# A change to a kernel

A Trainium2 kernel in raw Bass. Each change is traced through the code before it is run; then its result is given, and at the end why.

## The inputs

From the reference program:

~~~python
kernel_name = 'mk_vit_tower_d1_tok_img768_r4_505d01'
~~~

The reference program's inputs, by name, type and shape:

~~~text
x: float32 [32, 3, 96, 96]
L0_tok_stem_w: float32 [96, 3, 4, 4]
L0_tok_stem_b: float32 [96]
L0_tok_bn1_g: float32 [96]
L0_tok_bn1_b: float32 [96]
L0_tok_bn1_m: float32 [96]
L0_tok_bn1_v: float32 [96]
L0_tok_off_w: float32 [32, 96, 4, 4]
L0_tok_off_b: float32 [32]
L0_tok_dcn_w: float32 [192, 96, 4, 4]
L0_tok_dcn_b: float32 [192]
L0_tok_bn2_g: float32 [192]
L0_tok_bn2_b: float32 [192]
L0_tok_bn2_m: float32 [192]
L0_tok_bn2_v: float32 [192]
L0_attn_W_qkv: float32 [192, 576]
L0_attn_W_proj: float32 [192, 192]
L0_attn_b_proj: float32 [192]
L0_attn_gamma: float32 [192]
L0_attn_beta: float32 [192]
L0_attn_random_features: float32 [64, 16]
L0_ffn_Wg: float32 [3, 192]
L0_ffn_W1: float32 [3, 192, 768]
L0_ffn_b1: float32 [3, 768]
L0_ffn_W2: float32 [3, 768, 192]
L0_ffn_b2: float32 [3, 192]
~~~

## The kernel

This version passes the check below. Parts that the changes do not touch are left out, as marked.

~~~python
from contextlib import ExitStack
import numpy as np
import concourse.bass as bass
from concourse import mybir
F32 = mybir.dt.float32
I32 = mybir.dt.int32
ALU = mybir.AluOpType
ACT = mybir.ActivationFunctionType
AX = mybir.AxisListType
IMAGES, CIN, SIDE = 32, 3, 96
STRIDE = 4
C1, C2 = 96, 192
GRID = SIDE // STRIDE
OUT_SIDE = GRID // STRIDE
STEM_K = CIN * STRIDE * STRIDE
STEM_ROWS = 64 + STEM_K
TOK_IMG = OUT_SIDE * OUT_SIDE
TAPS = STRIDE * STRIDE
GROUP = 8
GROUPS = IMAGES // GROUP
SUB = GROUP // 2
ROWS = SUB * GRID
TOK = GROUP * TOK_IMG
SUBTOK = TOK // 2
COLS = TOK * TAPS // 128
FULL = TOK // 128
REST = TOK - 128 * FULL
BATCH = 4
BATCHES = COLS // BATCH
SLOTS = 6
CHUNKS = BATCH * C1 // 128
QUADS = TAPS // BATCH
CELL = 4 * C1
PIXEL = 2 * C1
PAD = GRID
HEADS, DH, M = 12, 16, 64
PAIRS = HEADS // 2
QK = 2 * C2 // 128
QUAD = 32
VW = DH + 1
EXPERTS, FF = 3, 768
FCH = FF // 128
TILES = ((0, 108), (108, 108), (216, 72))
TT = 108
ROWTILES = ((0, 128), (128, 128), (256, 32))
SPREAD = 128 * (FULL + 1)
ADDS = ((0, 0), (0, 1), (0, 2), (1, 2), (1, 1), (1, 0), (2, 2), (2, 0), (2, 1))
WIDE = 128
PART = C2 - WIDE
SLOPE = 0.01
EPS = 1e-5
def root_factors():
    lead = 0.27375925
    scale = lead ** 0.25
    factors = ((-0.90371225, 1.70764180), (-4.24306449, 5.26800198))
    return scale, *((b * scale, c * scale * scale) for b, c in factors)
ROOT = root_factors()
def tables():
    p = np.arange(128)[:, None]
    col = np.arange(COLS)[None, :]
    full = col < FULL * TAPS
    tok = np.where(full, 128 * (col // TAPS) + p, 128 * FULL + p % 32)
    tap = np.where(full, BATCH * (col % BATCH) + col % TAPS // BATCH, 4 * (col - FULL * TAPS) + p // 32)
    py, px = tok % TOK_IMG // OUT_SIDE, tok % OUT_SIDE
    point = np.stack([STRIDE * py + tap // STRIDE, STRIDE * px + tap % STRIDE], 2)
    row = PAD + tok // TOK_IMG * GRID * GRID
    r = np.arange(128)[:, None]
    c = np.arange(2 * M)[None, :]
    same_head = (r % 32) // DH == c // M
    head = np.concatenate([1.0 * same_head, -0.5 * same_head], 1)
    t = np.arange(TT)
    spread_tok = np.concatenate([np.arange(TOK), np.tile(np.arange(128 * FULL, TOK), QUADS - 1)])
    spread = spread_tok[None, :] // TOK_IMG == np.arange(GROUP)[:, None]
    f = np.float32
    return {
        "ident": np.eye(128, dtype=f),
        "point": point.reshape(128, 2 * COLS).astype(f),
        "row": row.astype(f),
        "head": head.astype(f),
        "own": (t[:, None] // TOK_IMG == np.arange(3)[None, :]).astype(f),
        "spread": spread.astype(f),
        "fold": (p % 32 == np.arange(32)[None, :]).astype(f),
    }
def build(nc, a, out):
    a = dict(a)
# ... lines 86 to 88 left out
    with ExitStack() as ctx:
# ... lines 90 to 113 left out
        w_up_rest = sb("w_up_rest", [128, EXPERTS, FCH // 2, 128])
        w_down = sb("w_down", [128, EXPERTS, FCH, C2])
        b_up = sb("b_up", [128, EXPERTS * FCH])
# ... lines 117 to 150 left out
        bup_nat = qk[0:EXPERTS * FCH, 2, 0:128]
# ... lines 152 to 174 left out
        hid = sb("hid", [128, 2, FCH, TOK])
# ... lines 176 to 191 left out
        banks = ctx.enter_context(nc.psum_tensor("bank", [128, 8, 512], F32))
# ... lines 193 to 198 left out
        bn_ready, bn_chain, feat_ready = sem("bn_ready"), sem("bn_chain"), sem("feat_ready")
        x_in, x_second, x_ready, xr_zeroed = sem("x_in"), sem("x_second"), sem("x_ready"), sem("xr_zeroed")
        xt_mm, xt_evac = sem("xt_mm"), sem("xt_evac")
        still_zero = sem("still_zero")
        stem_mm, bn_evac, bn_odd, h_ready = sem("stem_mm"), sem("bn_evac"), sem("bn_odd"), sem("h_ready")
        ht_mm, rows_act, rows_dve, h_stored = sem("ht_mm"), sem("rows_act"), sem("rows_dve"), [sem("h_stored0"), sem("h_stored1")]
        off_mm, part_ready, off_tok = sem("off_mm"), sem("part_ready"), sem("off_tok")
        idx_chain, idx_ready = sem("idx_chain"), sem("idx_ready")
        gathered = [sem(f"gathered{i}") for i in range(SLOTS)]
        first_corner, comb_chain, combined = sem("first_corner"), sem("comb_chain"), sem("combined")
        samp_mm, samp_evac = sem("samp_mm"), sem("samp_evac")
        parts_evac, rest_mm = sem("parts_evac"), sem("rest_mm")
        y_folded, y_rest = sem("y_folded"), sem("y_rest")
        dcn_mm, z_evac, h2_ready = sem("dcn_mm"), sem("z_evac"), sem("h2_ready")
        ones_ready, ld_img = sem("ones_ready"), sem("ld_img")
        dcn_scaled, w_dcn_mm = sem("dcn_scaled"), sem("w_dcn_mm")
        w_dcn_even, w_dcn_odd, bias_evac = sem("w_dcn_even"), sem("w_dcn_odd"), sem("bias_evac")
        ld_up, ld_down = sem("ld_up"), sem("ld_down")
        ln_chain, xn_ready = sem("ln_chain"), sem("xn_ready")
        t2_mm, t2_evac = sem("t2_mm"), sem("t2_evac")
        qk_mm, q_copied, q_squared = sem("qk_mm"), sem("q_copied"), sem("q_squared")
        v_mm, v_evac = sem("v_mm"), sem("v_evac")
        feat_mm, exp_done = sem("feat_mm"), sem("exp_done")
        kv_mm, kv_lo, kv_hi = sem("kv_mm"), sem("kv_lo"), sem("kv_hi")
        o_first = sem("o_first")
        out_mm, o_chain, o_evac, xa_ready = sem("out_mm"), sem("o_chain"), sem("o_evac"), sem("xa_ready")
        t3_mm, t3_evac = sem("t3_mm"), sem("t3_evac")
        proj_mm, ln2_chain, xf_ready = sem("proj_mm"), sem("ln2_chain"), sem("xf_ready")
        t4_mm, t4_evac = sem("t4_mm"), sem("t4_evac")
        rt_copied, logit_mm = sem("rt_copied"), sem("logit_mm")
        chosen_ready, spread_mm, gates_ready = sem("chosen_ready"), sem("spread_mm"), sem("gates_ready")
        gate_chain, logit_chain, logit_ready, prob_exp = sem("gate_chain"), sem("logit_chain"), sem("logit_ready"), sem("prob_exp")
        up_mm, gelu_done, down_mm, y_added = sem("up_mm"), sem("gelu_done"), sem("down_mm"), sem("y_added")
        y_biased, stored = sem("y_biased"), sem("stored")
# ... lines 233 to 239 stand in the diff
        EXPS, FEATS = 7, 5
        def running(g, k):
            if g == 0 or k < IN_SBUF:
                return acc[:, k % 3, :, :, :]
            return ps[k % 2][:, 0:CHUNKS * 128].rearrange("p (i j c) -> p i j c", i=CHUNKS, j=BATCH)
        def ring_slot(k):
            return (k + 3) % SLOTS
        def slot_done(g, k):
            per = [ring_slot(i) for i in range(BATCHES)]
            return 16 * BATCH * (g * per.count(ring_slot(k)) + per[:k + 1].count(ring_slot(k)))
        EARLY = 3
        ROWS_ON_DVE = (range(1, 12, 2), (1, 3, 4), (8,), ())
        STORE_PARTS = (3, 3, 3, 1)
        NAT_GATE, NAT_UP, NAT_FEAT = 376, 392, 416
        HALF_CELLS = PAD + (SUB * GRID - 1) * GRID
        DOWN_PLACES = (((7, 0), (4, 0), (4, 256)), ((7, 256), (4, 0), (4, 256)), ((7, 0), (4, 0), (6, 0)))
        def stored_by(g):
            return 32 * sum(STORE_PARTS[:g + 1])
        def tile_of(k):
            return k // QUADS
        def tokens_out(t):
            return ps[3][:, C2 * t:C2 * (t + 1)] if t < FULL else ps[2][0:REST, 256:256 + C2]
        def down_out(e, t):
            bank, first = DOWN_PLACES[e][t]
            return ps[bank][:, first:first + C2]
        def lower(i):
            return slice(PART * i, PART * (i + 1))
        def quad(r):
            return slice(QUAD * r, QUAD * (r + 1))
        def qk_bank(n):
            return ps[4 + n]
        def kv_bank(u):
            return ps[(0, 1, 4)[u % 3]]
        def up_bank(g, n):
# ... lines 274 to 297 left out
        def h_window(g, s, kh, kw):
# ... lines 299 to 302 left out
            if s == 0:
                return bass.AP(hid, at, [[2 * FCH * TOK, C1]] + steps)
# ... lines 305 to 328 left out
        def _(sp):
# ... lines 330 to 337 left out
            def store_edges(g):
                zeros = kv[:, :, :, :, :].rearrange("p t q i c -> p (t q i c)")
                last = GROUP * GRID * GRID
                done = edges if g == 0 else edges_later
                sp.dma_start(cells[g][0:PAD, 0:C1], zeros[0:PAD, 0:C1]).then_inc(done, 16)
                sp.dma_start(cells[g][last:last + PAD, C1:], zeros[0:PAD, 0:C1]).then_inc(done, 16)
# ... lines 344 to 368 left out
            def store_out(g):
                sp.wait_ge(y_added, 9 * (g + 1))
# ... lines 371 to 411 left out
            def step(g, has_last, has_next):
# ... lines 413 to 421 left out
                if has_last:
# ... lines 423 to 427 left out
        def _(pool):
# ... lines 429 to 465 left out
            def gather(g):
                pool.wait_ge(idx_ready, 2 * g + 1)
                pool.wait_ge(h_stored[0], stored_by(g))
                for k in range(BATCHES):
# ... lines 470 to 483 left out
                    elif later(g):
                        last = max(i for i in range(BATCHES) if ring_slot(i) == ring_slot(k))
                        pool.wait_ge(combined, BATCH * (BATCHES * (g - 1) + last + 1))
# ... lines 487 to 500 left out
            def step(g, has_last, has_next):
                if g == 0:
                    pool.wait_ge(edges_later, 32 * (GROUPS - 1))
                if has_next:
# ... lines 505 to 507 left out
        def _(pe):
# ... lines 509 to 511 left out
            def stem_x(g, s, first=0, last=3):
                pe.wait_ge(x_ready, 2 * g + s + 1)
                for j in range(first, last):
# ... lines 515 to 525 left out
            def stem_products(g, s, first=0, last=6):
                for i in range(first, last):
# ... lines 528 to 567 left out
            def offset_half(g, s):
                pe.wait_ge(h_ready, 6 * g + 3 * (s + 1))
                if s == 0:
# ... lines 571 to 574 left out
                    elif g == 3:
                        pe.wait_ge(y_added, 5)
# ... lines 577 to 598 left out
            def natural():
                pe.wait_ge(ld_nat, 16 * 3)
                pe.wait_ge(idx_chain, 1)
                for kt, (first, last) in enumerate(((0, WIDE), (WIDE, C2))):
                    pe.transpose(ps[4][0:last - first, NAT_GATE + 4 * kt:NAT_GATE + 4 * kt + 3], gate_nat[:, first:last], ident[0:3, 0:3])
                pe.transpose(ps[4][:, NAT_UP:NAT_UP + EXPERTS * FCH], bup_nat[:, :], ident[0:18, 0:18])
# ... lines 605 to 664 left out
            def fold_experts(g):
                pe.wait_ge(y_added, 9 * (g + 1))
                pe.matmul(ps[7][0:REST, 256:256 + C2], fold[:, :], y_parts[:, :], start=True, stop=True).then_inc(y_folded, 1)
            def last_pieces(g, k):
                if k == 0:
                    up(g, 0, 1)
                elif k == 1:
                    up(g, 0, 2)
                elif k == 2:
                    down(g, 0, 0)
                elif k == 3:
                    spread_gates(g)
                    up(g, 1, 0)
                elif k == 4:
                    down(g, 0, 1)
                elif k == 5:
                    down(g, 0, 2)
                elif k == 6:
                    up(g, 1, 1)
                elif k == 7 and g == 0:
                    up(g, 1, 2)
                elif k == 8 and g == 0:
                    down(g, 1, 2)
# ... lines 688 to 785 left out
            def dcn(g, has_last, has_next):
                for k in range(BATCHES):
                    dcn_turn(g, k)
                    if has_last:
                        last_pieces(g - 1, k)
                    dcn_products(g, k)
                if g == 1:
                    down(g - 1, 1, 1)
                fold_tokens(g)
                if g >= 2:
                    up(g - 1, 1, 2)
                    down(g - 1, 1, 2)
                    down(g - 1, 1, 1)
            def channels(g, src, ready, s, tiles, early_stem=False):
                for t, (t0, n) in enumerate(tiles):
# ... lines 801 to 803 left out
                    for m, (first, last) in enumerate(((0, WIDE), (WIDE, C2))):
                        mm = pe.transpose(ps[m][0:last - first, t0:t0 + n], src[0:n, t, first:last], ident[0:n, 0:n])
# ... lines 806 to 818 left out
            def qkv(g, has_last, has_next):
                if has_last:
                    pe.wait_ge(gelu_done, 18 * (g - 1) + 12)
                    pe.wait_ge(y_added, 9 * (g - 1) + 1)
# ... lines 823 to 830 left out
                else:
                    pe.wait_ge(y_added, 9 * (g - 1) + 5)
# ... lines 833 to 898 left out
                    if u >= 2:
                        pe.wait_ge(o_evac, 6 * g + (u - 1))
                    for i in range(3):
                        p = 3 * b + i
                        mm = pe.matmul(ps[2 + b][0:n, 102 * i:102 * i + 34 * ni], qp[:, p, t0:t0 + n],
                                       kv[:, t, p, 0:ni, :], start=True, stop=True)
                    mm.then_inc(out_mm, 1)
                    if g == 0 and b == 1:
                        stem_x(3, 0, t, t + 1)
            def project(g):
                pe.wait_ge(t3_evac, 3 * g + 1)
                for tiles in ((0, 1), (2,)):
                    if g == 0 and tiles == (2,):
                        pe.wait_ge(bn_evac, bn_done(3, 2))
                    for t in tiles:
                        t0, n = ROWTILES[t]
                        pe.matmul(ps[2 + t][0:n, 0:C2], lnT[:, 0, t0:t0 + n], w_proj[:, 0, :], start=True, stop=False)
                    pe.wait_ge(t3_evac, 3 * (g + 1))
                    for t in tiles:
                        t0, n = ROWTILES[t]
                        pe.matmul(ps[2 + t][0:n, 0:C2], lnT[lower(t % 2), 1, t0:t0 + n], w_proj[lower(t % 2), 1, :],
                                  start=False, stop=True).then_inc(proj_mm, 1)
            def logits(g):
                pe.wait_ge(rt_copied, g + 1)
                for kt, rows in enumerate((WIDE, PART)):
                    mm = pe.matmul(ps[3][0:GROUP, 0:EXPERTS], xbar[0:rows, kt, :], w_gate[0:rows, kt, :], start=(kt == 0), stop=(kt == 1))
                mm.then_inc(logit_mm, 1)
            def spread_gates(g):
                pe.wait_ge(chosen_ready, g + 1)
                for t in range(FULL + 1):
                    mm = pe.matmul(ps[4][:, 4 * t:4 * t + 3], spread[0:GROUP, 128 * t:128 * t + 128], chosen[:, :], start=True, stop=True)
                mm.then_inc(spread_mm, 1)
            def up_wide(g, e, q):
                for f in (2 * q, 2 * q + 1):
                    n = FCH * e + f
                    if n == 0:
                        pe.wait_ge(t4_evac, 3 * g + 1)
                    elif n == 1 and later(g):
                        pe.wait_ge(y_added, 9 * (g - 1) + 7)
                    elif up_free(g, n) > 0:
                        pe.wait_ge(gelu_done, 18 * g + up_free(g, n))
                    pe.matmul(up_bank(g, n)[:, 0:TOK], w_up[:, e, 128 * f:128 * f + 128], xfT[:, 0, :], start=True, stop=False)
            def up_rest(g, e, q):
                if e == 0 and q == 0:
                    pe.wait_ge(t4_evac, 3 * (g + 1))
                for i in range(2):
                    pe.matmul(up_bank(g, FCH * e + 2 * q + i)[:, 0:TOK], w_up_rest[lower(i), e, q, :], xfT[lower(i), 1, :],
                              start=False, stop=True).then_inc(up_mm, 1)
            def up(g, e, q):
                up_wide(g, e, q)
# ... lines 949 to 955 stand in the diff
                    pe.wait_ge(y_rest, g)
                elif e == 0 and t == 0:
                    pe.wait_ge(ld_down, 16 * 4)
                if e == 1:
                    pe.wait_ge(y_added, 9 * g + 3)
# ... lines 961 to 966 stand in the diff
                    else:
                        q = f % 4
                        mm = pe.matmul(down_out(e, t)[32 * q:32 * q + 32, :], hid[:, e % 2, f, t0:t0 + n],
                                       w_down[:, e, f, :], start=(f < 4), stop=(f + 4 >= FCH), skip_group_check=True)
                mm.then_inc(down_mm, 1)
            pe.wait_ge(still_zero, 1)
            still_products(3, 512)
            pe.wait_ge(ld_stem, 48)
            pe.wait_ge(zeroed, 2)
            pe.wait_ge(ld_bn, 16 * 10)
            pe.transpose(ps[5][0:96, 192:207], bn_nat[:, :], ident[0:15, 0:15])
            pe.transpose(ps[5][0:STEM_ROWS, 0:96], stem_nat[:, :], ident[0:96, 0:96]).then_inc(nat_mm, 1)
            still_products(2, 256)
            pe.wait_ge(xr_zeroed, 1)
            pe.wait_ge(nat_evac, 1)
            pe.wait_ge(bn_chain, 1)
            stem_x(0, 0)
            stem_products(0, 0, 0, 4)
            stem_x(0, 1, 0, 1)
            stem_products(0, 0, 4, 6)
            pe.wait_ge(ld_off, 16)
            for k in range(TAPS):
                mm = pe.transpose(ps[0][0:C1, 32 * k:32 * k + 32],
                                  off_nat.rearrange("o (c k) -> o c k", k=TAPS)[:, :, k], ident[0:32, 0:32])
            mm.then_inc(nat_mm, 1)
            for j in range(3):
                if j < 2:
                    stem_x(0, 1, j + 1, j + 2)
                stem_products(0, 1, 2 * j, 2 * j + 2)
            pe.wait_ge(nat_evac, 2)
            for u in range(6):
                row_unit(0, u)
            def step(g, has_last, has_next):
                if has_last:
                    logits(g - 1)
                if g >= 2:
                    fold_experts(g - 2)
                if has_last:
                    dcn(g, has_last, has_next)
                else:
                    dcn_first()
                if not has_last:
                    pe.wait_ge(ld_attn, 16 * 12)
                    pe.wait_ge(ld_img, 16)
                    pe.wait_ge(feat_ready, 1)
                if g == 1:
                    stem_rows(3)
                if g < 2:
                    for done, count in last_rows(g + 2, 11):
                        pe.wait_ge(done, count)
                channels(g, xn, xn_ready, t2_mm, ROWTILES)
                if g < 2:
                    offsets_by_token(g + 2)
                qkv(g, has_last, has_next)
                features(g)
                kv_sums(g)
                attend(g)
                if has_last:
                    up_wide(g - 1, 2, 0)
                channels(g, xa, xa_ready, t3_mm, TILES, early_stem=(g == 0))
                if g == 0:
                    stem_products(3, 0, 2, 4)
                if has_last:
                    up_rest(g - 1, 2, 0)
                project(g)
                if g == 0:
                    stem_products(3, 0, 4, 6)
                    stem_x(3, 1)
                    stem_products(3, 1)
                if has_last:
                    up(g - 1, 2, 1)
                    down(g - 1, 1, 0)
                    up(g - 1, 2, 2)
                    down(g - 1, 2, 2)
                    down(g - 1, 2, 0)
                channels(g, xf, xf_ready, t4_mm, ROWTILES)
                if g == 0:
                    pe.wait_ge(bn_evac, bn_done(3, 12))
                if not has_last:
                    pe.wait_ge(ld_up, 16 * 9)
                if has_last:
                    down(g - 1, 2, 1)
                up(g, 0, 0)
            steps(step)
            g = GROUPS - 1
            logits(g)
            fold_experts(g - 1)
            up(g, 0, 1)
            up(g, 0, 2)
            up(g, 1, 0)
            up(g, 1, 1)
            spread_gates(g)
            for u, (e, t) in enumerate(ADDS):
                if u == 0:
                    up(g, 1, 2)
                elif e == 1:
                    up(g, 2, u % 3)
                down(g, e, t)
            fold_experts(g)
        @block.scalar
        def _(act):
            def stem_xt(g, s=1, first=0, last=3):
                for j in range(first, last):
                    act.wait_ge(stem_mm, 12 * g + 2 * s * (j + 1))
                    act.wait_ge(xt_mm, 6 * g + 3 * s + j + 1)
                    act.activation(xt[:, 4 * j:4 * j + 4, :], ps[5 + (3 * s + j) % 2][0:STEM_ROWS, 0:4 * ROWS],
                                   ACT.Copy).then_inc(xt_evac, 1)
            def stem_bn(g, s, begin=0, end=6):
                if later(g):
                    act.wait_ge(h_stored[s], stored_by(g - 1))
                for i in range(begin, end, 2 if g == 0 else 1):
                    n = 6 * s + i
                    act.wait_ge(stem_mm, 12 * g + n + 1)
# ... lines 1080 to 1105 left out
                    first = 8 * j + i % 2
                    act.activation(h_home(g, half)[:, first:first + 7:2, :], stem_bank(g, i)[0:C1, 0:4 * ROWS], ACT.Identity,
                                   bias=bn_bias[:, 0:1], scale=bn_scale[:, 0:1]).then_inc(bn_evac, 1)
            def first_corners(g, k):
                act.wait_ge(gathered[ring_slot(k)], slot_done(g, k))
                if g == 0 and k >= 3:
                    act.wait_ge(samp_mm, k - 2)
                elif later(g) and k >= IN_SBUF + 2:
                    act.wait_ge(combined, BATCH * (BATCHES * g + k - 1))
                elif later(g) and k < IN_SBUF:
                    act.wait_ge(samp_mm, BATCHES * g)
                for j in range(BATCH):
                    ins = act.activation(running(g, k)[:, :, j, :], ring[:, ring_slot(k), j, 0:C1].rearrange("p (i c) -> p i c", c=32),
                                         ACT.Copy, scale=corners[:, g % 2, BATCH * k + j, 0, 0:1])
                ins.then_inc(first_corner, 1)
            def samp_copy(g, k):
                n = BATCHES * g + k
                act.wait_ge(samp_mm, n + 1)
                if n >= 2:
                    act.wait_ge(dcn_mm, n - 1)
                act.activation(samp[:, n % 2, :, :], ps[2][:, 0:CHUNKS * 128].rearrange("p (i t) -> p i t", i=CHUNKS),
                               ACT.Copy).then_inc(samp_evac, 1)
            def scale_dcn(i):
                m, q = i % 2, i // 2
                act.wait_ge(ld_dcn, 16)
                src = dcn_nat[:, m, :].rearrange("o (i c j q) -> o q i j c", i=CHUNKS, c=32, j=BATCH)[:, q, :, :, :]
                act.activation(dcn_perm[:, m, q, :].rearrange("o (i j c) -> o i j c", i=CHUNKS, j=BATCH), src, ACT.Copy,
                               scale=bn_scale[:, 1 + m:2 + m]).then_inc(dcn_scaled, 1)
            def dcn_weights(u):
                act.wait_ge(w_dcn_mm, u + 1)
                act.activation(w_dcn[:, 2 * u:2 * u + 2, :], ps[u % 3][:, 0:2 * C2].rearrange("p (n c) -> p n c", n=2),
                               ACT.Copy).then_inc(w_dcn_even, 1)
            def dcn_bias():
                act.wait_ge(w_dcn_mm, 7)
                act.activation(bias2, ps[3][0:1, 0:C2], ACT.Copy).then_inc(bias_evac, 1)
# ... lines 1141 to 1149 stand in the diff
                    gelus(g, 0, 2, 2)
                elif k == 1:
                    gelus(g, 0, 4, 2)
                elif k == 3:
                    gelus(g, 1, 0, 2)
                elif k == 6:
                    gelus(g, 1, 2, 2)
                elif k == 7 and g == 0:
                    gelus(g, 1, 4, 2)
# ... lines 1159 to 1174 stand in the diff
                    gelus(g - 1, 1, 4, 2)
            def rest_copy():
                act.wait_ge(dcn_mm, BATCHES)
                act.activation(xn[:, FULL, :], ps[2][:, 0:C2], ACT.Copy).then_inc(parts_evac, 1)
            def combine_first():
                scale_dcn(0)
                scale_dcn(1)
                scale_dcn(2)
                scale_dcn(3)
                scale_dcn(4)
                stem_turned(6)
                scale_dcn(5)
                row_copy(0, 6)
                scale_dcn(6)
                stem_turned(7)
                row_copy(0, 8)
                stem_scaled(6, 0, 1)
                stem_turned(8)
                stem_scaled(6, 1, 2)
                row_copy(0, 10)
                stem_turned(9)
                dcn_weights(0)
                scale_dcn(7)
                dcn_weights(2)
                stem_scaled(7)
                stem_turned(10)
                act.wait_ge(idx_ready, 2)
                first_corners(0, 0)
                dcn_weights(4)
                stem_scaled(8)
                first_corners(0, 1)
                row_copy(1, 0)
                stem_scaled(9)
                row_copy(1, 2)
                stem_turned(11)
# ... lines 1210 to 1214 left out
                first_corners(0, 2)
# ... lines 1216 to 1220 left out
                first_corners(0, 3)
# ... lines 1222 to 1226 left out
                first_corners(0, 4)
# ... lines 1228 to 1231 left out
                first_corners(0, 5)
# ... lines 1233 to 1242 left out
                first_corners(0, 6)
# ... lines 1244 to 1247 left out
                first_corners(0, 7)
# ... lines 1249 to 1254 left out
                first_corners(0, 8)
# ... lines 1256 to 1310 left out
            def gelus(g, e, start=0, count=FCH):
                if e >= 2:
                    act.wait_ge(down_mm, 9 * g + 3 * (e - 1))
                for f in range(start, start + count):
                    n = FCH * e + f
                    act.wait_ge(up_mm, 18 * g + n + 1)
                    act.activation(hid[:, e % 2, f, :], up_bank(g, n)[:, 0:TOK], ACT.Gelu,
                                   bias=b_up[:, n:n + 1]).then_inc(gelu_done, 1)
            def prob_exps(g):
                act.wait_ge(logit_ready, g + 1)
                act.activation(prob[:, :], logit[:, :], ACT.Exp).then_inc(prob_exp, 1)
            for i, name in enumerate(("stem_b", "bn1_g", "bn1_b", "bn1_m", "bn1_v")):
                act.dma_start(bn_nat[3 * i:3 * i + 1, :], w[name].rearrange("(m p) -> m p", m=1)).then_inc(ld_bn, 16)
            for i, name in enumerate(("dcn_b", "bn2_g", "bn2_b", "bn2_m", "bn2_v")):
                act.dma_start(bn_nat[3 * i + 1:3 * i + 3, :], w[name].rearrange("(m p) -> m p", m=2)).then_inc(ld_bn, 16)
            act.wait_ge(zeroed, 1)
            act.dma_start(offb[0:32, :], w["off_b"].rearrange("(c x) -> c x", x=1)).then_inc(ld_offb, 16)
            act.dma_start(gate_nat[:, :], w["Wg"]).then_inc(ld_nat, 16)
            act.dma_start(bup_nat[:, :], w["b1"].rearrange("e (f p) -> (e f) p", p=128)).then_inc(ld_nat, 16)
            act.dma_start(feat_nat[:, :, :], w["random_features"].unsqueeze(1).to_broadcast([M, 8, DH])).then_inc(ld_nat, 16)
            act.wait_ge(zeroed, 4)
            act.activation(rs_t[:, 0:1], mvar[:, 0, 0:1], ACT.Copy).then_inc(table_in, 1)
            stem_xt(0, 0)
            act.wait_ge(bn_ready, 1)
            stem_bn(0, 0, 0, 2)
            stem_xt(0, 1, 0, 1)
            stem_bn(0, 0, 2, 4)
            stem_xt(0, 1, 1, 2)
            stem_bn(0, 0, 4, 6)
            stem_xt(0, 1, 2, 3)
            stem_bn(0, 1)
            for u in (0, 2, 4):
                row_copy(0, u)
            def step(g, has_last, has_next):
                if has_last:
                    gelus(g - 1, 0, 0, 2)
                if g == 0:
# ... lines 1348 to 1353 stand in the diff
                squares(g)
# ... lines 1355 to 1360 stand in the diff
                if g == 0:
                    stem_bn(3, 0, 2, 6)
# ... lines 1363 to 1369 stand in the diff
                copy_banks(g, t4_mm, xfT, t4_evac)
            steps(step)
            gelus(GROUPS - 1, 0)
            prob_exps(GROUPS - 1)
            for e in range(1, EXPERTS):
                gelus(GROUPS - 1, e)
        @block.vector
        def _(dve):
            def rsqrt(chain, dst, x, ti, tt):
                scale, (b1, c1), (b2, c2) = ROOT
                q = ti.bitcast(F32)
                chain.link(dve.tensor_scalar(dst.bitcast(I32), x.bitcast(I32), -0.5, float(0x5F376000), ALU.mult, ALU.add))
                chain.link(dve.scalar_tensor_tensor(tt, x, scale, dst, ALU.mult, ALU.mult))
                chain.link(dve.tensor_tensor(tt, tt, dst, ALU.mult))
                chain.add(dve.scalar_tensor_tensor(q, tt, b1, tt, ALU.add, ALU.mult))
                chain.link(dve.scalar_tensor_tensor(x, tt, b2, tt, ALU.add, ALU.mult))
                chain.link(dve.scalar_tensor_tensor(x, x, c2, dst, ALU.add, ALU.mult))
                chain.link(dve.scalar_tensor_tensor(dst, q, c1, x, ALU.add, ALU.mult))
            def stem_bn_odd(s, first=0, last=3):
                for i in range(2 * first + 1, 2 * last, 2):
                    n = 6 * s + i
                    dve.wait_ge(stem_mm, n + 1)
                    first = 8 * (i // 2) + 1
                    dve.tensor_scalar(h[:, s, first:first + 7:2, :],
                                      stem_bank(0, n)[0:C1, 0:4 * ROWS].rearrange("c (x r) -> c x r", x=4),
                                      bn_scale[:, 0:1], bn_bias[:, 0:1], ALU.mult, ALU.add).then_inc(bn_odd, 1)
            def leaky(g, s, first=0, last=3):
                for j in range(first, last):
                    dve.wait_ge(bn_evac, bn_done(g, 6 * s + 2 * (j + 1)))
                    if g == 0:
                        dve.wait_ge(bn_odd, 3 * s + j + 1)
                    part_h = h_home(g, s)[:, 8 * j:8 * j + 8, :]
                    dve.scalar_tensor_tensor(part_h, part_h, SLOPE, part_h, ALU.mult, ALU.max).then_inc(h_ready, 1)
            def row_copy(g, u):
                s, j = u // 6, u % 6
# ... lines 1405 to 1438 left out
            def combine(g, first, last):
                chain = Chain(dve, comb_chain, g, 2 * BATCH * BATCHES, 2 * BATCH * first)
                for k in range(first, last):
                    dve.wait_ge(first_corner, BATCHES * g + k + 1)
                    for c in range(1, 4):
                        for j in range(BATCH):
                            if c > 1:
                                chain.wait(2 * BATCH * k + BATCH * (c - 2) + j + 1)
                            if c == 3 and j == 0 and (k > 2 or k == 2 and later(g)):
                                dve.wait_ge(samp_mm, BATCHES * g + (k - 2))
                            part_sum = running(g, k)[:, :, j, :]
                            ins = dve.scalar_tensor_tensor(acc[:, k % 3, :, j, :] if c == 3 else part_sum,
                                                           ring[:, ring_slot(k), j, C1 * c:C1 * (c + 1)].rearrange("p (i c) -> p i c", c=32),
                                                           corners[:, g % 2, BATCH * k + j, c % 2, c // 2:c // 2 + 1], part_sum,
                                                           ALU.mult, ALU.add)
                            if c < 3:
                                chain.add(ins)
                            else:
                                ins.then_inc(combined, 1)
# ... lines 1458 to 1562 left out
            def image_sums(g):
                dve.wait_ge(t4_evac, 3 * g + 1)
                dve.tensor_reduce(xbar[:, 0, :], xfT[:, 0, :].rearrange("c (i t) -> c i t", t=TOK_IMG), AX.X, ALU.add)
                dve.wait_ge(t4_evac, 3 * (g + 1))
                dve.tensor_reduce(xbar[0:PART, 1, :], xfT[0:PART, 1, :].rearrange("c (i t) -> c i t", t=TOK_IMG),
                                  AX.X, ALU.add).then_inc(rt_copied, 1)
# ... lines 1569 to 1594 left out
            def add_experts(g, first, last):
                if first == 0:
                    dve.wait_ge(stored, 48 * g + 1)
                for u in range(first, last):
                    e, t = ADDS[u]
                    n = ROWTILES[t][1]
                    if e > 0:
                        dve.wait_ge(y_added if t < FULL else y_biased, 9 * g + ADDS.index((e - 1, t)) + 1)
                    dve.scalar_tensor_tensor(y[0:n, t, :], b_down[0:n, e, :], gates[0:n, t, e:e + 1],
                                             (h3 if e == 0 else y)[0:n, t, :], ALU.mult, ALU.add).then_inc(y_biased, 1)
                    if (e, t) in ((1, 0),):
                        add_down(g, u)
                for u in range(first, last):
                    if ADDS[u] != (1, 0):
                        add_down(g, u)
            def add_down(g, u):
                e, t = ADDS[u]
                together = {(0, 1): (0, 2), (1, 2): (1, 1), (1, 0): (2, 0)}.get((e, t), (e, t))
                dve.wait_ge(down_mm, 9 * g + ADDS.index(together) + 1)
                dve.wait_ge(y_biased, 9 * g + u + 1)
                if t < FULL:
                    dve.scalar_tensor_tensor(y[:, t, :], down_out(e, t), gates[:, t, e:e + 1],
                                             y[:, t, :], ALU.mult, ALU.add).then_inc(y_added, 1)
                elif e == 0:
                    dve.wait_ge(y_folded, g)
                    dve.tensor_scalar(y_parts[:, :], down_out(e, t), gates[:, t, e:e + 1], None, ALU.mult).then_inc(y_added, 1)
                else:
                    dve.wait_ge(y_added, 9 * g + ADDS.index((e - 1, t)) + 1)
                    dve.scalar_tensor_tensor(y_parts[:, :], down_out(e, t), gates[:, t, e:e + 1],
                                             y_parts[:, :], ALU.mult, ALU.add).then_inc(y_added, 1)
# ... lines 1625 to 1655 left out
            def natural():
# ... lines 1657 to 1659 left out
                dve.tensor_copy(b_up[:, :], ps[4][:, NAT_UP:NAT_UP + EXPERTS * FCH])
# ... lines 1661 to 1667 left out
            def combine_first():
# ... lines 1669 to 1676 left out
                dcn_weights(3)
                leaky(1, 0, 1, 2)
                combine(0, 0, 1)
                dcn_weights(5)
                natural()
                row_copy(1, 1)
                leaky(1, 0, 2, 3)
                leaky(1, 1, 0, 1)
                combine(0, 1, 2)
                leaky(1, 1, 1, 2)
                row_copy(1, 3)
                leaky(1, 1, 2, 3)
                row_copy(1, 4)
                combine(0, 2, 3)
                leaky(2, 0, 0, 1)
                part_copy(1)
                combine(0, 3, 4)
                combine(0, 4, 5)
                sample_points(1)
                leaky(2, 0, 1, 2)
                leaky(2, 0, 2, 3)
                sample_corners(1)
                combine(0, 5, 6)
                leaky(2, 1, 0, 1)
                combine(0, 6, 7)
                leaky(2, 1, 1, 2)
                combine(0, 7, 8)
                combine(0, 8, 9)
                leaky(2, 1, 2, 3)
                row_copy(2, 8)
                dcn_tokens(0, range(FULL))
                dcn_tokens(0, (FULL,))
            dve.wait_ge(table_in, 1)
            def step(g, has_last, has_next):
                if has_last:
# ... lines 1712 to 1722 stand in the diff
                        leaky(3, 0)
                        leaky(3, 1)
                        add_experts(0, 3, 5)
                if has_last:
                    dcn_tokens(g, range(FULL))
                    dcn_tokens(g, range(FULL, FULL + 1))
                else:
                    combine_first()
                if not has_last:
                    dve.wait_ge(ld_attn, 16 * 12)
# ... lines 1733 to 1738 stand in the diff
                q_copies(g)
                values(g)
                if g < 2:
                    sample_corners(g + 2)
# ... lines 1743 to 1756 stand in the diff
            gate_logits(GROUPS - 1)
            rest_sum(GROUPS - 2)
            gate(GROUPS - 1)
            gates_copy(GROUPS - 1)
            add_experts(GROUPS - 1, 0, 3)
            add_experts(GROUPS - 1, 3, 5)
            add_experts(GROUPS - 1, 5, 9)
            rest_sum(GROUPS - 1)
_INS = ["x", "L0_tok_stem_w", "L0_tok_stem_b", "L0_tok_bn1_g", "L0_tok_bn1_b", "L0_tok_bn1_m", "L0_tok_bn1_v",
        "L0_tok_off_w", "L0_tok_off_b", "L0_tok_dcn_w", "L0_tok_dcn_b", "L0_tok_bn2_g", "L0_tok_bn2_b", "L0_tok_bn2_m",
        "L0_tok_bn2_v", "L0_attn_W_qkv", "L0_attn_W_proj", "L0_attn_b_proj", "L0_attn_gamma", "L0_attn_beta",
        "L0_attn_random_features", "L0_ffn_Wg", "L0_ffn_W1", "L0_ffn_b1", "L0_ffn_W2", "L0_ffn_b2"]
def kernel(**inputs):
    import numpy as _np
    import concourse.bacc as _bacc
    from concourse import mybir as _mybir
    from concourse.bass_utils import run_bass_kernel_spmd as _run
    nc = _bacc.Bacc("TRN2", target_bir_lowering=False, num_devices=1)
    arrays, aps = {}, {}
    for name in _INS:
        x = _np.ascontiguousarray(inputs[name])
        arrays[f"in_{name}_dram"] = x
        aps[name] = nc.dram_tensor(f"in_{name}_dram", x.shape, _mybir.dt.from_np(x.dtype), kind="ExternalInput").ap()
    for name, x in tables().items():
        arrays[f"table_{name}_dram"] = x
        aps[name] = nc.dram_tensor(f"table_{name}_dram", x.shape, _mybir.dt.from_np(x.dtype), kind="ExternalInput").ap()
    out = nc.dram_tensor("out_0_dram", (IMAGES, TOK_IMG, C2), _mybir.dt.float32, kind="ExternalOutput").ap()
    build(nc, aps, out)
    r = _run(nc, [arrays], core_ids=[0])
    return r.results[0]["out_0_dram"]
~~~

## The check

Each version is built for the chip and then run in the instruction-level simulator with its race detector on. The run must end, and the outputs must be finite and agree with the reference within bounds. A version can fail by a data race, a semaphore race, a deadlock, NaN or inf, wrong values, a read of memory that it has not written, or a refusal by the build. The simulator fills memory that was never written with NaN and refuses most reads of bytes that still belong to an earlier tile. The race detector takes semaphore waits and drains, with what follows from them, as order. Queue order serves between TensorE's matmuls and transposes, except in the row-tile case below; on another engine it does not order a compute instruction's write after an earlier compute instruction's read, whatever the distance. It also counts as data races, when nothing orders them, two engines on one PSUM bank and 32-partition quadrant, reads included; two matmuls from different row tiles of one tiling mode into one bank and quadrant; and two Pool instructions in which different Q7 cores both read or both write the same 16 partitions, the cores being counted from each operand's start partition. A wait on an engine's compute instruction covers its earlier compute instructions. Most reads of SBUF or PSUM bytes last written under another tensor's name are refused, padding included.

## Change 1, to the kernel above

~~~diff
--- before.py
+++ after.py
@@ -233,7 +233,7 @@
         edges, edges_later, table_in = sem("edges"), sem("edges_later"), sem("table_in")
         pool_turns, dve_turns = sem("pool_turns"), sem("dve_turns")
         still = h3[:, :, :].rearrange("p t c -> p (t c)")[:, 0:512]
-        IN_SBUF = 2
+        IN_SBUF = 3
         THIRD_BANKS = (7, 4, 5, 6, 7, 5, 7, 4, 3, 2, 7, 4)
         RSQRT = 7
         MOMENTS = 7 + RSQRT
@@ -949,7 +949,7 @@
                 up_rest(g, e, q)
             def down(g, e, t):
                 t0, n = ROWTILES[t]
-                pe.wait_ge(gelu_done, 18 * g + 6 * (e + 1))
+                pe.wait_ge(gelu_done, 18 * g + 6 * (e + 1) - 2)
                 if e == 0 and t == 1:
                     pe.wait_ge(gates_ready, g + 1)
                 if e == 0 and t == 0 and later(g):
@@ -961,6 +961,8 @@
                 if e == 2 and t == 1:
                     pe.wait_ge(y_added, 9 * g + 5)
                 for f in range(FCH):
+                    if f == FCH - 2:
+                        pe.wait_ge(gelu_done, 18 * g + 6 * (e + 1))
                     if t < FULL:
                         mm = pe.matmul(down_out(e, t), hid[:, e % 2, f, t0:t0 + n],
                                        w_down[:, e, f, :], start=(f == 0), stop=(f == FCH - 1))
@@ -1141,9 +1143,9 @@
             def dcn_bias_rows():
                 act.wait_ge(w_dcn_mm, 8)
                 act.activation(bias_rows[:, :], ps[3][:, C2:2 * C2], ACT.Copy).then_inc(bias_evac, 1)
-            def combine_start(g):
+            def corners_ahead(g, first, last):
                 act.wait_ge(idx_ready, 2 * g + 2)
-                for k in range(IN_SBUF):
+                for k in range(first, last):
                     first_corners(g, k)
             def last_pieces(g, k):
                 if k == 0:
@@ -1159,16 +1161,15 @@
             def combine(g, has_last):
                 if later(g):
                     act.wait_ge(out_mm, 6 * g)
-                for k in range(IN_SBUF, IN_SBUF + 2):
-                    first_corners(g, k)
+                first_corners(g, IN_SBUF)
                 for k in range(BATCHES):
                     if IN_SBUF <= k < BATCHES - 2:
                         first_corners(g, k + 2)
                     samp_copy(g, k)
-                    if has_last and k == 0:
+                    if k == 1:
+                        first_corners(g, IN_SBUF + 1)
                         prob_exps(g - 1)
-                    if has_last:
-                        last_pieces(g - 1, k)
+                    last_pieces(g - 1, k)
                 act.wait_ge(dcn_mm, BATCHES * (g + 1))
                 act.activation(xn[:, FULL, :], ps[2][:, 0:C2], ACT.Copy).then_inc(parts_evac, 1)
                 if g >= 2:
@@ -1348,6 +1349,8 @@
                     combine_first()
                 else:
                     combine(g, has_last)
+                if has_next:
+                    corners_ahead(g + 1, 0, 1)
                 if g == 1:
                     stem_ht(3)
                 copy_banks(g, t2_mm, lnT, t2_evac)
@@ -1355,6 +1358,8 @@
                 exps(g)
                 kv_high(g)
                 outputs_first(g)
+                if has_last and has_next:
+                    corners_ahead(g + 1, 1, 2)
                 if g == 0:
                     stem_bn(3, 0, 0, 2)
                 copy_banks(g, t3_mm, lnT, t3_evac)
@@ -1363,7 +1368,7 @@
                 if has_last:
                     gelus(g - 1, 2)
                 if has_next:
-                    combine_start(g + 1)
+                    corners_ahead(g + 1, 2 if has_last else 1, IN_SBUF)
                 if g == 0:
                     stem_xt(3, 1)
                     stem_bn(3, 1)
@@ -1712,11 +1717,11 @@
                     gate_logits(g - 1)
                     if g >= 2:
                         rest_sum(g - 2)
-                    combine(g, 2, 3)
+                    combine(g, 3, 4)
                     gate(g - 1)
-                    combine(g, 3, 5)
+                    combine(g, 4, 6)
                     gates_copy(g - 1)
-                    combine(g, 5, 7)
+                    combine(g, 6, 7)
                     add_experts(g - 1, 0, 3)
                     combine(g, 7, BATCHES)
                     if g == 1:
@@ -1733,6 +1738,8 @@
                 norm_in(g)
                 if g >= 2:
                     add_experts(g - 1, 3, 5)
+                if has_last and has_next:
+                    combine(g + 1, 0, 1)
                 if g < 2:
                     part_copy(g + 2)
                     sample_points(g + 2)
@@ -1743,14 +1750,16 @@
                 add_biases(g)
                 kv_low(g)
                 outputs(g)
+                if has_next:
+                    combine(g + 1, *((1, 2) if has_last else (0, 1)))
                 norms_out(g)
+                if has_last:
+                    add_experts(g - 1, 5, 8)
+                image_sums(g)
+                if has_last:
+                    add_experts(g - 1, 8, 9)
                 if has_next:
-                    combine(g + 1, 0, 1)
-                if has_last:
-                    add_experts(g - 1, 5, 9)
-                image_sums(g)
-                if has_next:
-                    combine(g + 1, 1, 2)
+                    combine(g + 1, 2 if has_last else 1, 3)
                 if not has_last:
                     dve.wait_ge(ld_down, 16 * 4)
             steps(step)
~~~

### Trace

1. The diff, in its order.
- `IN_SBUF` 2 to 3: batch 2's running sum moves from `ps[0]` to `acc[:, 2]`.
- `down`: the first `gelu_done` wait is lowered by 2, and the full wait moves to `f == FCH - 2`. It touches `hid`, the `DOWN_PLACES` banks and the `up_bank` banks.
- `combine_start` becomes `corners_ahead(g, first, last)`. It touches `acc`, `ring`, `first_corner`.
- ACT `combine`: corner 3, then corner 4 at k = 1, the rest as before. `prob_exps` moves to k = 1.
- ACT `step`: corners ahead are split over three places.
- DVE `step`: `combine` ranges shift to start at 3, and pieces of group g+1 move earlier.
- DVE tail: `image_sums(g)` moves between adds 5..7 and add 8.

2. Batch coverage. TOK = 288, COLS = 36, BATCHES = 9. In ACT for group 1, step 0 gives k = 0 and then 1, 2. `combine` gives 3, then 4 at k = 1, then k = 3..6 give 5..8. Groups 2 and 3 get 0, 1 and 2 by three calls. On DVE, 0, 1, 2 are combined ahead, then (3,4), (4,6), (6,7), (7,9). Each batch appears once and in order, so `Chain` starts at 8*first in sequence.

3. Does batch 2 in `acc` overwrite something live? `first_corners` for `later(g) and k < IN_SBUF` waits `samp_mm >= BATCHES * g`, so every transpose of the earlier groups has read `acc`. Batch 3 in `acc` slot 0 is written at c = 3 after `samp_mm >= 9g + 1`. In PSUM, k = 3 takes `ps[1]` and k = 4 takes `ps[0]`; k = 5 waits `combined >= 4*(9g + 4)`, batches 0..3, which frees `ps[1]`. k = 8 waits for batches 0..6, which frees `ps[0]`. Closed by `k >= IN_SBUF + 2`.

4. Do the earlier calls wait on later work? `first_corners(g+1, 0)` needs `gathered` on slot 3, whose gather waits for batch 6 of group g. DVE has combined it before `norm_in`. Slots 4 and 5 need batches 7 and 8, also past. `idx_ready >= 2g + 4` comes from `sample_corners(g+1)`, made one step earlier, or in `combine_first` for group 1. Group 2's rows are stored in step 0, since `stem_bn(3, 0, 0, 2)` waits `stored_by(2)` there. The SP order for group 3's rows is in lines left out. The printed lines show no cycle.

5. Does moving `prob_exps` to k = 1 block the gate? DVE runs `combine(g, 3, 4)`, then `gate(g-1)`. ACT at k = 1 needs `samp_mm >= 9g + 2`, for which batches 0 and 1 are already combined. PE needs `chosen_ready` only at k = 3, and `dcn_turn` 3 needs batch 3, combined before the gate. `gates_copy` follows batch 5, whose corner is issued at ACT k = 3 before `samp_copy(g, 3)`. PE needs the gates at k = 4. No cycle.

6. `image_sums(g)` before add 8. Previously `rt_copied` followed add 8, so `logits(g)` put PE behind it. What does so now? In the next step, `logits` writes only `ps[3]`, then `fold_experts` waits `y_added >= 9 * (g + 1)` for the group whose add 8 is in question. Later PE writes to `ps[4]` come after that. In the tail `fold_experts(g - 1)` likewise precedes `up`. Closed. Adds 5..7 need `down(2, 2)` and `down(2, 0)`, which PE issues before the t4 transposes, so `image_sums` cannot stall them.

7. `down` and `hid`. With e = 0 the first wait is 18g + 4: gelus n = 0..3 are done, so `hid[:, 0, 0..3]` is written. At f = 4 the wait is 18g + 6, covering f = 4 and 5. For t = 2, f = 4, 5 accumulate in quadrants 0 and 1 after that wait. The data read by each matmul is covered.

8. `down` and PSUM. The old full wait also said that ACT had finished reading the `up_bank` of the last two gelus. Does an output of `down` share a bank with them? Places for e = 0 and e = 1 are banks 7 and 4. For e = 2, `DOWN_PLACES[2][2]` is (6, 0). The body of `up_bank` is left out, so the banks must be inferred from printed uses.

9. During the dcn loop `ps[0]`, `ps[1]` hold running sums, `ps[2]` and `ps[3]` hold samples and tokens, `ps[4]` the gates and down outputs, `ps[7]` down outputs. Banks 5 and 6 remain for `up`. Further, `n == 1 and later(g)` waits `y_added >= 9 * (g - 1) + 7`, which is exactly add u = 6, (2, 2), the reader of bank 6. That places n = 1 in bank 6. n = 0 needs only `t4_evac`, consistent with bank 5. `qkv` writes `qk_bank` 4..6 after `gelu_done >= 18 * (g - 1) + 12`, again consistent with banks 5 and 6 belonging to `up`.

10. For e = 2 in the steady steps, `up(g-1, 2, 1)` and `up(g-1, 2, 2)` come just after `project`, which writes banks 2, 3 and 4 for DVE to read. Banks 0 and 1 serve the t3 and t4 transposes, and bank 7 holds down outputs. `up_wide` waits only on `gelu_done` there. So n = 16 and 17 lie in 5 and 6, in either order; alternation from n = 1 gives n = 17 in bank 6.

11. The sequence in step g = 1 is `up(0, 2, 2)`, `down(0, 1, 0)` already being past, then `down(0, 2, 2)`. Its first wait is `gelu_done >= 18 * 0 + 18 - 2 = 16`, meaning n = 0..15 have been evacuated. Then f = 0..3 issue matmuls with `start=True` into `ps[6][32q:32q+32, 0:192]`, all four quadrants. ACT's gelus for n = 16 and 17 are not covered by count 16, and one of them still reads `up_bank(...)[:, 0:TOK]` of bank 6, columns 0:288. The wait for 18 stands only before f = 4. No other wait in `down` for e = 2, t = 2 exists: `y_added` is tested for e == 1 and for t == 1 only.

12. Per the Trainium skill's PSUM page, TensorE writing and ScalarE reading one bank and quadrant collide, and `start=True` overwrites the columns it covers. PE needs nothing from ACT between count 16 and those matmuls, so the write is unordered with the gelu read. The bytes coincide too, and the up result could be lost before it is read. The detector would meet the unordered pair first; wrong values would be its consequence.

13. Weighing: the corner schedule, the counts and the `image_sums` move hold. The fault is the lowered wait in `down(g, 2, 2)`, whose output bank 6 is very probably the bank of one of the last two `up` products. The reservation is that `up_bank` itself is left out. The forecast is a data race on PSUM bank 6 between TensorE and ScalarE.

Verdict before the run: it fails with a data race (chance of passing: 19 in 100).

### Result

The version failed with a data race.

~~~text
PsumBankConflict: PSUM bank conflict (core 0): Activation READ(bank) and the earlier PE WRITE(bank) both use PSUM bank 6, partitions 0-31, and nothing orders them: the earlier instruction is PE instruction #982 and engine Activation is only synchronized with PE instructions through #981.
Prior Instruction I-2276 :  PE Matmult wait:S[gelu_done]>=16 out=[dt.float32@bank_set+3072:[[4096, 32], [1, 192]]] in=[dt.float32@w_down_set+2304:[[3456, 128], [1, 192]], dt.float32@hid_set+256:[[3456, 128], [1, 32]]] start_tensor_calc=True stop_tensor_calc=False tile_size=(128, 32) tile_position=(0, 0) 
Current Instruction I-3883 : ACT Activation wait:S[up_mm]>=18 out=[dt.float32@hid_set+1440:[[3456, 128], [1, 288]]] in=[dt.float32@bank_set+3072:[[4096, 128], [1, 288]], dt.float32@b_up_set+17:[[18, 128], [1, 1]], 1, 0] func=ActivationFunctionType.Gelu  update:S[gelu_done]++1
~~~

## Trying a fix

Steps 11 and 12 found it: PE's `start` matmul of `down(0, 2, 2)`, released at `gelu_done` 16, writes bank 6, which ACT's gelu n = 17 (`up_mm>=18`) still reads. That output needs the full count before f = 0; the other printed places use banks 4 and 7.

~~~diff
--- before.py
+++ after.py
@@ -950,5 +950,5 @@
             def down(g, e, t):
                 t0, n = ROWTILES[t]
-                pe.wait_ge(gelu_done, 18 * g + 6 * (e + 1) - 2)
+                pe.wait_ge(gelu_done, 18 * g + 6 * (e + 1) - (0 if (e, t) == (2, 2) else 2))
                 if e == 0 and t == 1:
                     pe.wait_ge(gates_ready, g + 1)
~~~

With 18g + 18 awaited before the first matmul of `down(g, 2, 2)`, every gelu read of bank 6 precedes its writes. The wait returns to the old count, so it adds no cycle. The early start stays for the outputs in banks 4 and 7. The risk is a second fault: the hidden `up_bank` may use banks 4 or 7 somewhere, or the moved corners may meet a left-out line. Passing looks likely. Chance of passing: 82 in 100.

The patched version passed the check.

The run confirms that the full count before `down(g, 2, 2)` removes the conflict; the patched version was not run on a chip. It cures the fault. It gives up the early start of that output. "The early start stays for the outputs in banks 4 and 7" goes too far: `down(g, 2, 0)` and `down(g, 2, 1)` follow it, so the full count is already reached. Only (0, 0) and (1, 2) can start early.

## Why change 1 failed

The rule is in the message and in the Trainium skill's PSUM page: a TensorE write and a ScalarE read of one PSUM bank and quadrant need an order between them. The earlier kernel was protected by waiting for all six gelus of the expert on entry to `down`. A chip would be harmed: an overlap raises `PSUM_COLLISION`, and an early `start=True` replaces products not yet read (not run).

The trace in hindsight. Steps 11 and 12 decided it, and they hold: every printed line of `down` bears out that no other wait applies. Steps 9 and 10 inferred `up_bank`, whose body is left out, from the wait on add index 6. The message settles that doubt for n = 17; bank 5 for n = 16 stays likely. Step 4 rested partly on left-out SP and gather lines, and step 5 on the left-out `dcn_turn`. The patched version keeps the corner schedule and the `image_sums` move, so both passed the simulator there.

To carry over. When an entry wait is lowered so that the first matmuls of a product start early, check the output bank as well as the operands. The old count may also have held the write back from a bank that the last, now uncovered, evacuations still read.
